# A change to a kernel

A Trainium2 kernel in raw Bass. Each change is traced through the code before it is run; then its result is given, and at the end why.

## The inputs

The reference program's inputs, by name, type and shape:

~~~text
x: float32 [12500, 64]
src: int32 [212500]
dst: int32 [212500]
edge_attr_32: float32 [212500, 32]
edge_type_200: int32 [212500]
L0_gnn_r: float32 [200, 64]
L0_gnn_W: float32 [64, 64]
L1_gnn_W1: float32 [64, 160]
L1_gnn_b1: float32 [64]
L1_gnn_W2: float32 [64, 64]
L1_gnn_b2: float32 [64]
L1_gnn_w_ih: float32 [192, 64]
L1_gnn_w_hh: float32 [192, 64]
L1_gnn_b_ih: float32 [192]
L1_gnn_b_hh: float32 [192]
L2_gnn_W1: float32 [64, 128]
L2_gnn_b1: float32 [128]
L2_gnn_W2: float32 [128, 64]
L2_gnn_b2: float32 [64]
L2_gnn_eps: float32 [1]
L3_gnn_W_l: float32 [64, 64]
L3_gnn_b_l: float32 [64]
L3_gnn_W_r: float32 [64, 64]
~~~

## The kernel

This version passes the check below. Parts that the changes do not touch are left out, as marked.

~~~python
from contextlib import ExitStack
import concourse.bass as bass
from concourse import mybir
ALU = mybir.AluOpType
ACT = mybir.ActivationFunctionType
AX_X = mybir.AxisListType.X
F32 = mybir.dt.float32
BF16 = mybir.dt.bfloat16
I32 = mybir.dt.int32
P = 128
N_NODES = 12500
N_EDGES = 212500
F = 64
EDGE_F = 32
HID = 128
J = 104
NP = J * P
JG = 4
GN = JG * P
# ... lines 20 to 22 left out
K = 8
ST = K * P
SUPERS = -(-N_EDGES // ST)
SUPERS += SUPERS % 2
HALF = SUPERS // 2
TILES = SUPERS * K
EP = TILES * P
PAD_NODE = N_NODES
PARTS = 3
PART_ROWS = NP + P
PACK = P
BASE_MAX = NP - P
EPS = 1e-5
RING = 4
# ... lines 37 to 43 stand in the diff
        eng.wait_ge(sem, value)
def first_then_loop(eng, n):
    yield 0
    with eng.Fori(1, n) as i:
        yield i
def gnn_kernel(nc, x_in, src_steps, src_singles, src_cols, dst_cols, edge_t, w0bd, w1ab, w1c, w2x, wihx, whx,
               w21, b21, w22, b22, eps_in, wl3, wr3b, out):
    with ExitStack() as ctx:
        def sb(c, name, shape, dt=F32):
            return c.enter_context(nc.sbuf_tensor(name, shape, dt))
        def psum(c, name, shape, dt=F32):
            return c.enter_context(nc.psum_tensor(name, shape, dt))
        def lasting_sem(name):
            return ctx.enter_context(nc.semaphore(name))
        stage_sems = []
        def sem(name):
            stage_sems.append(nc.alloc_semaphore(name=name))
            return stage_sems[-1]
# ... lines 62 to 65 left out
        u_tab = nc.dram_tensor("u_tab", [NP, F], F32).ap()
        a_tab = nc.dram_tensor("a_tab", [NP, F], F32).ap()
        b_tab = nc.dram_tensor("b_tab", [NP, F], F32).ap()
        h2_tab = nc.dram_tensor("h2_tab", [NP, F], F32).ap()
        h3_tab = nc.dram_tensor("h3_tab", [NP, F], F32).ap()
        parts_tab = nc.dram_tensor("parts_tab", [PARTS * PART_ROWS, F], F32).ap()
        parts = [parts_tab[k * PART_ROWS:(k + 1) * PART_ROWS, :] for k in range(PARTS)]
        cnt_tab = nc.dram_tensor("cnt_tab", [J, P], F32).ap()
        def by_node(tab):
            return tab[0:NP, :].rearrange("(j p) f -> p j f", p=P)
        x_nm = sb(ctx, "x_nm", [P, J, F])
        h_nm = sb(ctx, "h_nm", [P, J, F])
        acc_t = sb(ctx, "acc_t", [P, NP])
# ... lines 79 to 81 left out
        base_all = sb(ctx, "base_all", [P, SUPERS + 1])
        meta = sb(ctx, "meta", [1, SUPERS], I32)
        meta_lag = sb(ctx, "meta_lag", [1, SUPERS], I32)
        cumx = sb(ctx, "cumx", [1, SUPERS], I32)
# ... lines 86 to 104 left out
        def hold(eng, semaphore, value):
            if not (isinstance(value, int) and value <= 0):
                eng.wait_ge(semaphore, value)
                eng.sem_inc(passed, 1)
# ... lines 109 to 111 left out
        class Norm:
            def __init__(self, c, turn, smalls_before, bounds):
                self.sq = sb(c, f"sq_{turn}", [P, 2, J // 3, F])
                self.st = sb(c, f"st_{turn}", [P, 5, J])
                self.chunks_before = (turn - 1) * CHUNKS
# ... lines 117 to 122 left out
            def center(self, dve, c):
# ... lines 124 to 127 left out
                dve.tensor_tensor(h_nm[:, cc, :], x_nm[:, cc, :], st[:, 1, cc, None].to_broadcast([P, width, F]),
# ... lines 129 to 135 left out
            def rescale(self, dve, c):
# ... lines 137 to 140 left out
                dve.scalar_tensor_tensor(out=h_nm[:, cc, :], in0=h_nm[:, cc, :], scalar=0.0,
                                         in1=st[:, 1, cc, None].to_broadcast([P, width, F]), op0=ALU.max,
                                         op1=ALU.mult).then_inc(normed, 1)
            def square(self, act, c):
# ... lines 145 to 148 left out
                nc.scalar.activation(self.sq[:, c % 2, 0:cc.stop - cc.start, :], h_nm[:, cc, :],
# ... lines 150 to 154 left out
            def store(self, sp, table, stored_before):
                for c, cc in enumerate(self.chunks):
                    sp.wait_ge(normed, CHUNKS + self.chunks_before + c + 1)
                    sp.dma_start(by_node(table)[:, cc, :], h_nm[:, cc, :]).then_inc(table_stored, 16)
# ... lines 159 to 166 left out
        with ExitStack() as ph:
# ... lines 168 to 174 left out
            cols_i = sb(ph, "cols_i", [P, 2, TILES], I32)
            code_i = sb(ph, "code_i", [P, 2, TILES], I32)
# ... lines 177 to 180 left out
            iota_i = sb(ph, "iota_i", [P, P], I32)
            pidx_i = sb(ph, "pidx_i", [P, 1], I32)
# ... lines 183 to 185 left out
            range_p = sb(ph, "range_p", [P, 2, SUPERS])
            range_c = sb(ph, "range_c", [HALF, 2, 4])
            more_i = sb(ph, "more_i", [HALF, 2, 2], I32)
            rows = sb(ph, "rows", [1, 5, SUPERS])
# ... lines 190 to 197 left out
            src_in, dst_in, x_loaded, w_loaded, biases_in = (
                sem("src_in"), sem("dst_in"), sem("x_loaded"), sem("w_loaded"), sem("biases_in"))
            iotas, zeros_ready, zeroed, idents = sem("iotas"), sem("zeros_ready"), sem("zeroed"), sem("idents")
            prep, spare_row_ready = sem("prep"), sem("spare_row_ready")
            ranges_ready, ranges_turned, range_cols, ranges_spread = (
                sem("ranges_ready"), sem("ranges_turned"), sem("range_cols"), sem("ranges_spread"))
            los, his, counted = sem("los"), sem("his"), sem("counted")
            zero_ready, his_coded, deg_ready, deg_rooted = (
                sem("zero_ready"), sem("his_coded"), sem("deg_ready"), sem("deg_rooted"))
            srcf_ready, dstf_ready, tails_set, pool_coded = (
                sem("srcf_ready"), sem("dstf_ready"), sem("tails_set"), sem("pool_coded"))
            b2_negated, gate_folded, gate_kept = sem("b2_negated"), sem("gate_folded"), sem("gate_kept")
            summed, mean_ready, x_centered, x_squared, x_rooted = (
                sem("summed"), sem("mean_ready"), sem("x_centered"), sem("x_squared"), sem("x_rooted"))
            def stretch(eng, low, high):
# ... lines 213 to 215 left out
                with eng.Fori(low, high) as i:
                    yield i
            with nc.Block() as block:
                @block.sync
                def _(sp):
# ... lines 221 to 224 left out
                    for k in range(PARTS):
                        sp.dma_start(parts[k].rearrange("(p j) f -> p (j f)", p=P),
                                     acc_t[:, 0:(J + 1) * F]).then_inc(zeroed, 16)
                    for c, end in enumerate(ends):
                        cc = slice(ends[c - 1] if c else 0, end)
                        sp.wait_ge(normed, c + 1)
                        sp.dma_start(by_node(u_tab)[:, cc, :], h_nm[:, cc, :]).then_inc(table_stored, 16)
                    sp.wait_ge(zeroed, 16 * PARTS)
                @block.gpsimd
                def _(pool):
# ... lines 235 to 242 left out
                    pool.memset(base_all[:, SUPERS:SUPERS + 1], 0.0).then_inc(tails_set, 1)
# ... lines 244 to 257 left out
                def _(act):
# ... lines 259 to 265 left out
                    nc.scalar.activation(w2x_sb[0:F, F + 1:F + 2], w2x_sb[0:F, F:F + 1], ACT.Copy,
                                         scale=-1.0).then_inc(b2_negated, 1)
                    act.wait_ge(x_loaded, 16)
                    for j in range(J):
                        nc.scalar.activation(h_nm[:, j, :], x_nm[:, j, :], ACT.Copy,
                                             accum_out=stat[:, 0, j:j + 1]).then_inc(summed, 1)
                    act.wait_ge(summed, J)
                    nc.scalar.activation(stat[:, 1, :], stat[:, 0, :], ACT.Copy, scale=-1.0 / F).then_inc(mean_ready, 1)
                    act.wait_ge(mean_ready, 1)
                    for j in range(J):
                        nc.scalar.activation(h_nm[:, j, :], x_nm[:, j, :], ACT.Identity,
                                             bias=stat[:, 1, j:j + 1]).then_inc(x_centered, 1)
                    act.wait_ge(x_centered, J)
                    for j in range(J):
                        if j >= 4:
                            act.wait_ge(x_squared, j - 3)
                        nc.scalar.activation(dump[:, j % 4, :], h_nm[:, j, :], ACT.Square,
# ... lines 283 to 290 left out
                    nc.scalar.activation(wc_sb[:, :], ps_wc[0:F + 2, 0:4 * F], ACT.Copy).then_inc(gate_kept, 1)
                @block.vector
                def _(dve):
# ... lines 294 to 307 left out
                    def one_hots(low, high):
                        for i in stretch(dve, low, high):
                            for b in range(2):
                                u = 2 * i + b
                                tiles = bass.ds(u * UT, UT)
# ... lines 313 to 327 left out
                    dve.tensor_scalar(spare_row[:, :], pidx[:, :], float(NP), None, ALU.add).then_inc(spare_row_ready, 1)
# ... lines 329 to 363 left out
                    for c in range(2):
                        half = slice(c * HALF, (c + 1) * HALF)
                        step(dve.tensor_copy(base_all[:, half], ps_b[:, 0, c * P:c * P + HALF]))
                        step(dve.tensor_copy(rows[:, 0, half], ps_b[0:1, 1, c * P:c * P + HALF]))
                        step(dve.tensor_copy(meta[:, half], ps_b[0:1, 2, c * P:c * P + HALF]))
# ... lines 369 to 383 left out
                    for c, end in enumerate(ends):
                        first = ends[c - 1] if c else 0
                        dve.scalar_tensor_tensor(out=h_nm[:, first:end, :], in0=h_nm[:, first:end, :], scalar=0.0,
                                                 in1=stat[:, 4, first:end, None].to_broadcast([P, end - first, F]),
# ... lines 388 to 436 left out
        def window_parts_of(s, eng, table=meta):
            word = eng.value_load(table[0:1, bass.ds(s, 1)], min_val=0, max_val=BASE_MAX * PACK + PACK - 1)
            return word // PACK, word % PACK
        def window_parts(i, b, eng, table=meta):
# ... lines 441 to 447 left out
        with ExitStack() as ph:
# ... lines 449 to 456 left out
            row_at = sb(ph, "row_at", [P, 2, K], I32)
# ... lines 458 to 465 left out
            win_in = [sem(f"l0_win_in{b}") for b in range(2)]
            win_x, rel_f, rel_ready, dst_spread, src_spread = (
                sem(f"l0_{n}") for n in ("win_x", "rel_f", "rel_ready", "dst_spread", "src_spread"))
            hot_ready, same_ready, dup_ready, ndup_ready, small, at_ready = (
                sem(f"l0_{n}") for n in ("hot_ready", "same_ready", "dup_ready", "ndup_ready", "small", "at_ready"))
            earlier_set = sem("l0_earlier_set")
            relx_ready, dstx_spread, hotx_ready, msgx_done = (
                sem(f"l0_{n}") for n in ("relx_ready", "dstx_spread", "hotx_ready", "msgx_done"))
            msg_main, msg_done, msg_copied, tot_done, tot_copied = (
                sem(f"l0_{n}") for n in ("msg_main", "msg_done", "msg_copied", "tot_done", "tot_copied"))
            with nc.Block() as block:
                @block.sync
                def _(sp):
                    sp.wait_ge(table_stored, 16 * CHUNKS)
                    for i in first_then_loop(sp, HALF):
                        for b in range(2):
# ... lines 482 to 484 left out
                            sp.dma_start(u_win[:, b, :], u_tab[bass.ds(base, P), :]).then_inc(win_in[b], 16)
                            with sp.If(more > 0):
                                seen = before(sp, s)
                                with sp.Fori(0, more) as w:
                                    hold(sp, msg_main, s + 1)
                                    hold(sp, msgx_done, seen + w + 1)
                                    sp.dma_start(u_win[:, b, :],
                                                 u_tab[bass.ds(further(sp, base, w), P), :]).then_inc(win_x, 16)
                                    hold(sp, win_x, (seen + w + 1) * 16)
                @block.vector
                def _(dve):
                    def relate(b, s):
                        need(dve, dst_spread, s - 1)
                        dve.tensor_scalar(rel[:, b, :], dstf[:, bass.ds(s * K, K)], base_all[:, bass.ds(s, 1)], -1.0,
# ... lines 499 to 504 left out
                    for i in first_then_loop(dve, HALF):
                        for b in range(2):
                            s = 2 * i + b
                            tiles = bass.ds(s * K, K)
                            word = dve.value_load(meta[0:1, bass.ds(s, 1)], min_val=0, max_val=BASE_MAX * PACK + PACK - 1)
# ... lines 510 to 552 left out
                def _(pe):
                    def spread(b, s):
# ... lines 555 to 561 left out
                        for k in range(K):
                            for half, of_node in enumerate((src_lo, src_hi)):
                                last = pe.matmul(ps_src[:, k, :], of_node[:, bass.ds(s * K + k, 1)].to_broadcast([P, P]),
                                                 identb[:, :], start=(half == 0), stop=(half == 1))
# ... lines 566 to 576 left out
                    for i in first_then_loop(pe, HALF):
                        for b in range(2):
                            s = 2 * i + b
                            word = pe.value_load(meta[0:1, bass.ds(s, 1)], min_val=0, max_val=BASE_MAX * PACK + PACK - 1)
# ... lines 581 to 607 left out
                    sum_tile_sources(1, SUPERS - 1)
                @block.scalar
                def _(act):
                    def copy_total(b, s, i_of):
# ... lines 612 to 614 left out
                        nc.scalar.activation(total[:, b, :, :], ps_tot[:, :, :], ACT.Copy).then_inc(tot_copied, 1)
                    for i in first_then_loop(act, HALF):
                        for b in range(2):
# ... lines 618 to 622 left out
                            nc.scalar.activation(msg[:, b, :, :], ps_msg[:, b, :, :], ACT.Copy).then_inc(msg_copied, 1)
                    copy_total(1, SUPERS - 1, HALF - 1)
                @block.gpsimd
                def _(pool):
                    for i in first_then_loop(pool, HALF):
                        for b in range(2):
# ... lines 629 to 631 left out
                            for k in range(K):
# ... lines 633 to 636 left out
                                pool.indirect_dma_start(
                                    parts_tab[:, :], bass.IndirectOffsetOnAxis(ap=row_at[:, b, k:k + 1], axis=0),
# ... lines 639 to 644 left out
        with ExitStack() as ph:
# ... lines 646 to 660 left out
            pair_added, agg_ready, agg_turned, agg_t_ready, out_ready, upd_ready, x_updated = (
                sem(f"n0_{n}") for n in ("pair_added", "agg_ready", "agg_turned", "agg_t_ready", "out_ready", "upd_ready", "x_updated"))
            turned, turned_copied, ab_done, ab_copied = (
                sem(f"n0_{n}") for n in ("turned", "turned_copied", "ab_done", "ab_copied"))
            part_in = [sem(f"n0_part_in{c}") for c in range(CHUNKS)]
            ab_out = [sem(f"n0_ab_out{b}") for b in range(3)]
            def chunk_of(g):
                return sum(g >= e for e in ends)
            with nc.Block() as block:
                @block.sync
                def _(sp):
                    for c, cc in enumerate(norm.chunks):
                        for k in range(PARTS):
                            sp.dma_start(sums[k][:, cc, :], by_node(parts[k])[:, cc, :]).then_inc(part_in[c], 16)
                    for g in range(GROUPS):
                        sp.wait_ge(ab_copied, g + 1)
                        for end, tab in enumerate((a_tab, b_tab)):
                            rows_of = tab[g * GN:(g + 1) * GN, :].rearrange("(j p) f -> p j f", p=P)
                            sp.dma_start(rows_of, ab[:, g % 3, end, :, :]).then_inc(ab_out[g % 3], 16)
# ... lines 680 to 694 left out
                def _(dve):
# ... lines 696 to 700 left out
                    for g in range(GROUPS):
# ... lines 702 to 708 left out
                        for c, end in enumerate(ends[:-1]):
# ... lines 710 to 721 left out
                def _(pe):
# ... lines 723 to 739 left out
                    def turn_h(g):
# ... lines 741 to 743 left out
                        for q in range(2):
                            j = g * JG + 2 * q
                            last = pe.transpose(ps_ht[:, g % AB, q, :],
                                                h_nm[:, j:j + 2, :].rearrange("p a f -> p (a f)"), ident[:, :])
# ... lines 748 to 766 left out
                def _(act):
                    def keep_sum(g):
# ... lines 769 to 771 left out
                        nc.scalar.activation(agg_t[:, g % AB, :, :], ps_at[:, g % AB, 0:2, :],
                                             ACT.Copy).then_inc(agg_t_ready, 1)
                    def keep_h(g):
# ... lines 775 to 777 left out
                        nc.scalar.activation(h_t[:, g % AB, :, :], ps_ht[:, g % AB, 0:2, :],
                                             ACT.Copy).then_inc(turned_copied, 1)
                    def keep_ends(g):
# ... lines 781 to 783 left out
                        nc.scalar.activation(ab[:, g % 3, :, :, :].rearrange("p e (q c) f -> p q e (c f)", c=2),
                                             ps_ab[:, g % AB, :, :].rearrange("p q (e m) -> p q e m", e=2),
                                             ACT.Copy).then_inc(ab_copied, 1)
                    for t in range(GROUPS + LAG + 2):
# ... lines 788 to 790 left out
                            keep_h(t - LAG)
                        if t >= LAG + 2:
                            keep_ends(t - LAG - 2)
                        for c, end in enumerate(ends[:-1]):
                            if t == end + 1:
                                norm.square(act, c)
                            if t == end + 3:
                                norm.root(act, c)
                        if t == GROUPS:
# ... lines 800 to 812 stand in the diff
        end_stage()
        with ExitStack() as ph:
            idx = sb(ph, "idx1", [P, RING, K], I32)
            edge = sb(ph, "edge", [EDGE_F + 1, RING, ST])
            b_win = sb(ph, "b_win", [P, RING, F])
            a_rows = sb(ph, "a_rows", [P, RING, K, F])
            pre = sb(ph, "pre", [P, 2, K, F])
            rel = sb(ph, "rel1", [P, 2, K])
            relb = sb(ph, "relb1", [P, 2, K], BF16)
# ... lines 822 to 830 left out
            idx_in, win_in, edge_in, landed = ([sem(f"l1_{n}{r}") for r in range(RING)]
                                               for n in ("idx_in", "win_in", "edge_in", "landed"))
            iota_set, cleared, ones_ready, win_x, rel_f, rel_ready, dst_spread, hot_t_ready, hot_ready = (
                sem(f"l1_{n}") for n in ("iota_set", "cleared", "ones_ready", "win_x", "rel_f", "rel_ready", "dst_spread",
                                         "hot_t_ready", "hot_ready"))
            relx_ready, dstx_spread, hotx_ready, prex_done, segx_hot, segx_done = (
                sem(f"l1_{n}") for n in ("relx_ready", "dstx_spread", "hotx_ready", "prex_done", "segx_hot", "segx_done"))
            pre_main, pre_done, pre_added, act_ready, seg_main, acc_done = (
                sem(f"l1_{n}") for n in ("pre_main", "pre_done", "pre_added", "act_ready", "seg_main", "acc_done"))
            with nc.Block() as block:
                @block.sync
                def _(sp):
                    for i in first_then_loop(sp, TURNS):
                        for r in range(RING):
                            s = RING * i + r
                            base, more = window_parts_of(s, sp)
                            hold(sp, landed[r], LANDED * i)
                            sp.dma_start(idx[:, r, :], src_steps[bass.ds(s, 1), :, :].rearrange("s p k -> p (s k)")
                                         ).then_inc(idx_in[r], 16)
                            hold(sp, pre_done, s - RING + 1)
                            sp.dma_start(edge[:, r, :], edge_t[:, bass.ds(s * ST, ST)]).then_inc(edge_in[r], 16)
                            sp.dma_start(b_win[:, r, :], b_tab[bass.ds(base, P), :]).then_inc(win_in[r], 16)
                            with sp.If(more > 0):
                                seen = before(sp, s)
                                with sp.Fori(0, more) as w:
                                    hold(sp, pre_main, s + 1)
                                    hold(sp, prex_done, seen + w + 1)
                                    sp.dma_start(b_win[:, r, :],
                                                 b_tab[bass.ds(further(sp, base, w), P), :]).then_inc(win_x, 16)
                                    hold(sp, win_x, (seen + w + 1) * 16)
                @block.gpsimd
                def _(pool):
                    gather_rows(pool, idx, idx_in, a_tab, a_rows, landed, pre_added)
                @block.vector
                def _(dve):
# ... lines 866 to 874 left out
                    def relate(b, s):
                        need(dve, dst_spread, s - 1)
                        need(dve, hot_ready, s - 1)
                        dve.tensor_scalar(rel[:, b, :], dstf[:, bass.ds(s * K, K)], base_all[:, bass.ds(s, 1)], -1.0,
# ... lines 879 to 881 left out
                    def accumulate(b, s, base):
                        cols = acc_t[0:F + 1, bass.ds(base, P)]
# ... lines 884 to 886 left out
                    def further_sums(b, s):
                        base, more = window_parts_of(s, dve)
                        with dve.If(more > 0):
# ... lines 890 to 893 left out
                            with dve.Fori(0, more) as w:
# ... lines 895 to 899 left out
                                far = acc_t[0:F + 1, bass.ds(further(dve, base, w), P)]
# ... lines 901 to 903 left out
                    for i in first_then_loop(dve, TURNS):
                        for r in range(RING):
                            s = RING * i + r
# ... lines 907 to 917 left out
                            with dve.If(more > 0):
                                if not (isinstance(s, int) and s == 0):
                                    further_sums(1 - b, s - 1)
                                own_more = dve.value_load(meta[0:1, bass.ds(s, 1)], min_val=0,
                                                          max_val=BASE_MAX * PACK + PACK - 1) % PACK
# ... lines 923 to 942 left out
                            dve.wait_ge(landed[r], LANDED * i + LANDED)
                            dve.tensor_tensor(pre[:, b, :, :], ps_pre[:, b, :, :], a_rows[:, r, :, :],
                                              ALU.add).then_inc(pre_added, 1)
                    base, more = window_parts_of(SUPERS - 1, dve)
                    accumulate(1, SUPERS - 1, base)
                    further_sums(1, SUPERS - 1)
                @block.tensor
                def _(pe):
# ... lines 951 to 978 left out
                    for i in first_then_loop(pe, TURNS):
                        for r in range(RING):
                            s = RING * i + r
                            b = r % 2
                            last_base, more = window_parts_of(s, pe, meta_lag)
                            first = isinstance(s, int) and s == 0
# ... lines 985 to 989 left out
                            if not first:
# ... lines 991 to 997 left out
                            with pe.If(more > 0):
                                if not first:
# ... lines 1000 to 1019 left out
                    sum_by_node(1, SUPERS - 1)
                    further_sums(1, SUPERS - 1)
                @block.scalar
                def _(act):
                    act.wait_ge(ones_ready, 1)
                    for i in first_then_loop(act, TURNS):
                        for r in range(RING):
                            s = RING * i + r
# ... lines 1028 to 1031 left out
        with ExitStack() as ph:
# ... lines 1033 to 1045 left out
            cnt_out, cnt_back, cnt_turned, cnt_copied, cnt_max = (
                sem(f"n2_{n}") for n in ("cnt_out", "cnt_back", "cnt_turned", "cnt_copied", "cnt_max"))
            h_turned, h_t_ready, g_done, rz_ready, rh, pre_n, n_ready, d1, d2, d3, x_done = (
                sem(f"n2_{n}") for n in ("h_turned", "h_t_ready", "g_done", "rz_ready", "rh", "pre_n", "n_ready", "d1",
                                         "d2", "d3", "x_done"))
            with nc.Block() as block:
# ... lines 1052 to 1059 left out
                def _(pe):
                    def turn(g):
                        if g >= HBUF:
                            pe.wait_ge(h_t_ready, g - HBUF + 1)
                        for q in range(2):
                            j = g * JG + 2 * q
                            last = pe.transpose(ps_ht[:, g % HBUF, q, :],
                                                h_nm[:, j:j + 2, :].rearrange("p a f -> p (a f)"), ident[:, :])
                        last.then_inc(h_turned, 1)
                    turn(0)
                    for g in range(GROUPS):
                        if g + 1 < GROUPS:
                            turn(g + 1)
# ... lines 1073 to 1085 left out
                def _(act):
                    def keep_turned(g):
# ... lines 1088 to 1090 left out
                        nc.scalar.activation(h_t[:, g % HBUF, :, :], ps_ht[:, g % HBUF, 0:2, :],
                                             ACT.Copy).then_inc(h_t_ready, 1)
# ... lines 1093 to 1100 left out
                    for g in range(GROUPS):
# ... lines 1102 to 1110 left out
                        for c, end in enumerate(ends[:-1]):
# ... lines 1112 to 1119 left out
                    nc.scalar.activation(cnt_n[:, :], ps_ht[:, 0, 2, 0:J], ACT.Copy).then_inc(cnt_copied, 1)
                @block.gpsimd
                def _(pool):
                    for g in range(GROUPS):
# ... lines 1124 to 1128 left out
                        pool.tensor_tensor(mix[:, b, :, :], h_nm[:, cols, :], new[:, b, :, :], ALU.subtract).then_inc(d1, 1)
# ... lines 1130 to 1134 left out
                def _(dve):
# ... lines 1136 to 1140 left out
                    for g in range(GROUPS):
# ... lines 1142 to 1152 left out
                        for c, end in enumerate(ends[:-1]):
# ... lines 1154 to 1158 left out
                            if g == end + 4:
                                norm.rescale(dve, c)
                    update(GROUPS - 2)
                    update(GROUPS - 1)
                    dve.wait_ge(x_done, GROUPS)
                    norm.center(dve, CHUNKS - 1)
                    norm.variance(dve, CHUNKS - 1)
                    norm.rescale(dve, CHUNKS - 1)
                    dve.wait_ge(cnt_copied, 1)
# ... lines 1168 to 1185 stand in the diff
                ps_iota = psum(ph, f"ps_iota{layer}", [P, 4, P])
                h_pair = sb(ph, f"h_pair{layer}", [P, 2, F])
                ps_pair = psum(ph, f"ps_pair{layer}", [F, 4 * P])
                if layer == 2:
                    ps_bias = psum(ph, "ps_bias2", [P, 8, F])
                    bias_set, pair_staged, pair_turned, pair_added, bias_added = (
                        sem(f"l2_{n}") for n in ("bias_set", "pair_staged", "pair_turned", "pair_added", "bias_added"))
                if layer == 3:
                    h_pair_t = sb(ph, "h_pair_t3", [F + 1, 2 * P])
                    ps_own = psum(ph, "ps_own3", [P, 8, F])
                    ones_set, pair_staged, pair_turned, pair_t_ready, own_done, own_kept = (
                        sem(f"l3_{n}") for n in ("ones_set", "pair_staged", "pair_turned", "pair_t_ready", "own_done",
# ... lines 1198 to 1208 stand in the diff
                with nc.Block() as block:
# ... lines 1210 to 1235 stand in the diff
                            return dve.tensor_tensor(hot[:, b, :, :], ps_iota[:, 0:1, :].to_broadcast([P, K, P]),
                                                     offsets[:, :, None].to_broadcast([P, K, P]), ALU.is_equal)
                        dve.tensor_copy(ps_iota[:, 0, :], iotab[:, :]).then_inc(iota_set, 1)
                        if layer == 2:
                            dve.tensor_copy(ps_bias[:, 0, :], b22_sb[:, :]).then_inc(bias_set, 1)
                            dve.wait_ge(bias_set, 1)
                        def add_own(i):
                            pair = bass.ds(2 * i, 2)
                            hold(dve, bias_added, i)
                            dve.tensor_tensor(x_nm[:, pair, :], x_nm[:, pair, :],
                                              ps_bias[:, 0:1, :].to_broadcast([P, 2, F]), ALU.add).then_inc(bias_added, 1)
                            own = acc_t[0:F, bass.ds(i * 2 * P, 2 * P)]
                            hold(dve, acc_done, RING * i + 3)
                            hold(dve, pair_added, i)
                            hold(dve, pair_turned, i + 1)
                            dve.scalar_tensor_tensor(out=own, in0=ps_pair[:, 0:2 * P], scalar=eps1[0:F, 0:1], in1=own,
                                                     op0=ALU.mult, op1=ALU.add).then_inc(pair_added, 1)
                            dve.wait_ge(pair_added, i + 1)
                        if layer == 3:
                            dve.memset(h_pair_t[F:F + 1, :], 1.0).then_inc(ones_set, 1)
# ... lines 1256 to 1264 stand in the diff
                                dve.tensor_scalar(rel[:, :], dstf[:, bass.ds(s * K, K)], base_all[:, bass.ds(s, 1)],
                                                  None, ALU.subtract).then_inc(rel_ready, 1)
# ... lines 1267 to 1274 stand in the diff
                                dve.tensor_tensor(cols, cols, ps_seg[0:F, b, 0, :], ALU.add).then_inc(acc_done, 1)
                                with dve.If(more > 0):
                                    seen = before(dve, s)
                                    hold(dve, acc_done, s + 1)
                                    hold(dve, hot_ready, s + 1)
                                    with dve.Fori(0, more) as w:
                                        dve.tensor_scalar(rel[:, :], rel[:, :], -float(P), None, ALU.add)
                                        dve.drain()
                                        one_hots(b, rel).then_inc(segx_hot, 1)
                                        hold(dve, segx_done, seen + w + 1)
                                        far = acc_t[0:F, bass.ds(further(dve, base, w), P)]
                                        dve.tensor_tensor(far, far, ps_seg[0:F, b, 0, :], ALU.add)
                                        dve.drain()
                    if layer == 2:
# ... lines 1289 to 1321 stand in the diff
                            hold(pe, pair_staged, i + 1)
                            hold(pe, pair_added if layer == 2 else pair_t_ready, i)
                            for c in range(2):
                                last = pe.transpose(ps_pair[:, c * P:(c + 1) * P], h_pair[:, c, :], ident[:, :])
                            last.then_inc(pair_turned, 1)
                        def own_terms(i):
                            hold(pe, pair_t_ready, i + 1)
                            hold(pe, own_kept, i)
                            for c in range(2):
                                last = pe.matmul(ps_own[:, c, :], h_pair_t[:, c * P:(c + 1) * P], wr3_sb[:, :],
                                                 start=True, stop=True)
# ... lines 1333 to 1354 stand in the diff
                                for k in range(K):
                                    last = pe.matmul(ps_seg[0:F, b, 0, :], rows_of[:, r, k, :], hot[:, b, k, :],
                                                     start=(k == 0), stop=(k == K - 1))
                                last.then_inc(seg_main, 1)
                                with pe.If(more > 0):
                                    seen = before(pe, s)
                                    with pe.Fori(0, more) as w:
                                        hold(pe, segx_hot, seen + w + 1)
                                        for k in range(K):
                                            last = pe.matmul(ps_seg[0:F, b, 0, :], rows_of[:, r, k, :], hot[:, b, k, :],
                                                             start=(k == 0), stop=(k == K - 1))
                                        last.then_inc(segx_done, 1)
                                pe.drain().then_inc(seg_done, 1)
# ... lines 1368 to 1370 left out
        with ExitStack() as ph:
# ... lines 1372 to 1377 left out
            hid_done, hid_ready, out_ready, x_done = (
                sem(f"n3_{n}") for n in ("hid_done", "hid_ready", "out_ready", "x_done"))
            with nc.Block() as block:
# ... lines 1381 to 1400 left out
                def _(act):
                    for g in range(GROUPS):
# ... lines 1403 to 1407 left out
                        for c, end in enumerate(ends[:-1]):
# ... lines 1409 to 1415 left out
                def _(dve):
                    for g in range(GROUPS):
# ... lines 1418 to 1421 left out
                        for c, end in enumerate(ends[:-1]):
# ... lines 1423 to 1439 left out
        with ExitStack() as ph:
# ... lines 1441 to 1446 left out
            l_done, meaned, summed, x_done, stored = (
                sem(f"n4_{n}") for n in ("l_done", "meaned", "summed", "x_done", "stored"))
            with nc.Block() as block:
# ... lines 1450 to 1477 left out
                def _(pool):
                    for g in range(NG):
                        cols = slice(g * GB, (g + 1) * GB)
                        pool.wait_ge(meaned, g + 1)
                        pool.tensor_tensor(lin[:, g % LIN, :, :], lin[:, g % LIN, :, :], h_nm[:, cols, :],
                                           ALU.add).then_inc(summed, 1)
                @block.sync
                def _(sp):
                    first = 0
                    for end in ends:
                        cc = slice(first * GB, end * GB)
                        sp.wait_ge(x_done, end)
                        sp.dma_start(by_node(out)[:, cc, :], x_nm[:, cc, :]).then_inc(stored, 16)
                        first = end
                    sp.wait_ge(stored, 16 * len(ends))
def _laid_out(v, np):
    def f32(shape):
        return np.zeros(shape, np.float32)
    x = f32((NP, F))
# ... lines 1497 to 1524 left out
    return {
        "x_in": x,
        "src_steps": ids["src"].reshape(SUPERS, K, P).transpose(0, 2, 1),
        "src_singles": ids["src"].reshape(TURNS, RING * K, P)[:, RING * K - 1, :].reshape(1, TURNS * P),
# ... lines 1529 to 1545 left out
def kernel(**inputs):
# ... lines 1547 to 1552 left out
    aps = {n: nc.dram_tensor(n, a.shape, mybir.dt.from_np(a.dtype), kind="ExternalInput").ap()
           for n, a in arrays.items()}
    aps["out"] = nc.dram_tensor("out", (NP, F), F32, kind="ExternalOutput").ap()
# ... lines 1556 to 1558 left out
~~~

## The check

Each version is built for the chip and then run in the instruction-level simulator with its race detector on. The run must end, and the outputs must be finite and agree with the reference within bounds. A version can fail by a data race, a semaphore race, a deadlock, NaN or inf, wrong values, a read of memory that it has not written, or a refusal by the build. The simulator fills memory that was never written with NaN and refuses most reads of bytes that still belong to an earlier tile. The race detector takes semaphore waits and drains, with what follows from them, as order. Queue order serves between TensorE's matmuls and transposes, except in the row-tile case below; on another engine it does not order a compute instruction's write after an earlier compute instruction's read, whatever the distance. It also counts as data races, when nothing orders them, two engines on one PSUM bank and 32-partition quadrant, reads included; two matmuls from different row tiles of one tiling mode into one bank and quadrant; and two Pool instructions in which different Q7 cores both read or both write the same 16 partitions, the cores being counted from each operand's start partition. A wait on an engine's compute instruction covers its earlier compute instructions. Most reads of SBUF or PSUM bytes last written under another tensor's name are refused, padding included.

## Change 1, to the kernel above

~~~diff
--- before.py
+++ after.py
@@ -37,7 +37,9 @@
 TURNS = SUPERS // RING
 LANDED = 16 * K
 SINGLE = 8
-assert SUPERS % RING == 0
+SLOTS = 2 * RING
+ROUNDS = SUPERS // SLOTS
+assert SUPERS % SLOTS == 0
 assert GROUPS % 2 == 0 and J % CHUNKS == 0 and PAD_NODE + P <= NP <= PACK * P and HALF <= P
 def need(eng, sem, value):
     if not (isinstance(value, int) and value <= 0):
@@ -800,13 +802,13 @@
                             norm.square(act, CHUNKS - 1)
                         if t == GROUPS + 2:
                             norm.root(act, CHUNKS - 1)
-        def gather_rows(pool, idx, idx_in, table, dest, landed, used, last_tiles=K):
-            for i in first_then_loop(pool, TURNS):
-                for r in range(RING):
-                    s = RING * i + r
-                    hold(pool, used, s - RING + 1)
+        def gather_rows(pool, idx, idx_in, table, dest, landed, used, ring=RING, last_tiles=K):
+            for i in first_then_loop(pool, SUPERS // ring):
+                for r in range(ring):
+                    s = ring * i + r
+                    hold(pool, used, s - ring + 1)
                     hold(pool, idx_in[r], 16 * i + 16)
-                    for k in range(last_tiles if r == RING - 1 else K):
+                    for k in range(last_tiles if r % RING == RING - 1 else K):
                         pool.indirect_dma_start(
                             dest[:, r, k, :], None, table[:, :],
                             bass.IndirectOffsetOnAxis(ap=idx[:, r, k:k + 1], axis=0)).then_inc(landed[r], 16)
@@ -1168,18 +1170,18 @@
                     dve.tensor_scalar(rcnt[:, :], cnt_n[:, :], -1.0, 1.0, ALU.add, ALU.max).then_inc(cnt_max, 1)
                     dve.wait_ge(cnt_max, 1)
                     dve.reciprocal(rcnt[:, :], rcnt[:, :]).then_inc(cnt_max, 1)
-        def single_rows(eng, kind, wanted, table, dest, at, i, parts, in_place):
+        def single_rows(eng, kind, wanted, table, dest, slot, turn, parts, in_place):
             for first in range(parts.start, parts.stop, SINGLE):
                 _, nodes = nc.values_load_multi_w_load_instructions(
-                    wanted[0:1, bass.ds(i * P + first, SINGLE)], engines=[kind], min_val=0, max_val=NP - 1,
+                    wanted[0:1, bass.ds(turn * P + first, SINGLE)], engines=[kind], min_val=0, max_val=NP - 1,
                     skip_runtime_bounds_check_because="identifiers of nodes are smaller than the table")
                 for p, node in enumerate(nodes):
-                    eng.dma_start(dest[first + p:first + p + 1, RING - 1, K - 1, :],
-                                  table[bass.ds(node, 1), :]).then_inc(in_place[at], 16)
+                    eng.dma_start(dest[first + p:first + p + 1, slot, K - 1, :],
+                                  table[bass.ds(node, 1), :]).then_inc(in_place, 16)
         def edge_sums(layer, table):
             with ExitStack() as ph:
-                idx = sb(ph, f"idx{layer}", [P, RING, K], I32)
-                rows_of = sb(ph, f"h_rows{layer}", [P, RING, K, F])
+                idx = sb(ph, f"idx{layer}", [P, SLOTS, K], I32)
+                rows_of = sb(ph, f"h_rows{layer}", [P, SLOTS, K, F])
                 rel = sb(ph, f"rel{layer}", [P, K])
                 hot = sb(ph, f"hot{layer}", [P, 2, K, P])
                 ps_seg = psum(ph, f"ps_seg{layer}", [P, 2, 4, P])
@@ -1198,11 +1200,11 @@
                                                  "own_kept"))
                 wanted = sb(ph, f"wanted{layer}", [1, TURNS * P], I32)
                 wanted_in = sem(f"l{layer}_wanted_in")
-                single_in = [sem(f"l{layer}_single_in{q}") for q in range(5)]
+                single_in = [[sem(f"l{layer}_single_in{half}_{q}") for q in range(5)] for half in range(2)]
                 sp_parts = (slice(0, 24), slice(24, 48), slice(48, 64))
                 act_parts = (slice(64, 96), slice(96, P))
-                idx_in = [sem(f"l{layer}_idx_in{r}") for r in range(RING)]
-                landed = [sem(f"l{layer}_landed{r}") for r in range(RING)]
+                idx_in = [sem(f"l{layer}_idx_in{r}") for r in range(SLOTS)]
+                landed = [sem(f"l{layer}_landed{r}") for r in range(SLOTS)]
                 cleared, iota_set, rel_ready, hot_ready, seg_main, seg_done, acc_done, segx_hot, segx_done = (
                     sem(f"l{layer}_{n}") for n in ("cleared", "iota_set", "rel_ready", "hot_ready", "seg_main",
                                                    "seg_done", "acc_done", "segx_hot", "segx_done"))
@@ -1210,26 +1212,28 @@
                     @block.sync
                     def _(sp):
                         def load_index(i, r):
-                            hold(sp, landed[r], (LANDED - 16 * (r == RING - 1)) * i)
-                            sp.dma_start(idx[:, r, :], src_steps[bass.ds(RING * i + r, 1), :, :].rearrange("s p k -> p (s k)")
+                            hold(sp, landed[r], (LANDED - 16 * (r % RING == RING - 1)) * i)
+                            sp.dma_start(idx[:, r, :], src_steps[bass.ds(SLOTS * i + r, 1), :, :].rearrange("s p k -> p (s k)")
                                          ).then_inc(idx_in[r], 16)
-                        for i in first_then_loop(sp, TURNS):
+                        for i in first_then_loop(sp, ROUNDS):
                             first = isinstance(i, int)
                             if first:
-                                for r in range(RING):
+                                for r in range(SLOTS):
                                     load_index(i, r)
                                 sp.dma_start(wanted[:, :], src_singles).then_inc(wanted_in, 16)
                                 sp.wait_ge(wanted_in, 16)
-                            for r in range(RING):
-                                if r == 0:
-                                    hold(sp, seg_done, RING * i)
+                            for r in range(SLOTS):
+                                half, q = r // RING, r % RING
                                 if not first:
                                     load_index(i, r)
-                                if r < len(sp_parts):
-                                    single_rows(sp, mybir.EngineType.SP, wanted, table, rows_of, r, i, sp_parts[r], single_in)
+                                if q == 0:
+                                    hold(sp, seg_done, SLOTS * i + RING * half - RING)
+                                if q < len(sp_parts):
+                                    single_rows(sp, mybir.EngineType.SP, wanted, table, rows_of, RING * half + RING - 1,
+                                                2 * i + half, sp_parts[q], single_in[half][q])
                     @block.gpsimd
                     def _(pool):
-                        gather_rows(pool, idx, idx_in, table, rows_of, landed, seg_done, K - 1)
+                        gather_rows(pool, idx, idx_in, table, rows_of, landed, seg_done, SLOTS, K - 1)
                     @block.vector
                     def _(dve):
                         def one_hots(b, offsets):
@@ -1256,9 +1260,9 @@
                         dve.memset(acc_t[:, :], 0.0).then_inc(cleared, 1)
                         dve.wait_ge(iota_set, 1)
                         dve.wait_ge(cleared, 1)
-                        for i in first_then_loop(dve, TURNS):
-                            for r in range(RING):
-                                s = RING * i + r
+                        for i in first_then_loop(dve, ROUNDS):
+                            for r in range(SLOTS):
+                                s = SLOTS * i + r
                                 b = r % 2
                                 base, more = window_parts_of(s, dve)
                                 hold(dve, hot_ready, s)
@@ -1267,8 +1271,8 @@
                                 hold(dve, seg_done, s - 1)
                                 hold(dve, rel_ready, s + 1)
                                 one_hots(b, rel).then_inc(hot_ready, 1)
-                                if layer == 2 and r == 3:
-                                    add_own(i)
+                                if layer == 2 and r % RING == 3:
+                                    add_own(2 * i + r // RING)
                                 cols = acc_t[0:F, bass.ds(base, P)]
                                 hold(dve, acc_done, s)
                                 hold(dve, seg_main, s + 1)
@@ -1289,33 +1293,37 @@
                         @block.scalar
                         def _(act):
                             act.wait_ge(wanted_in, 16)
-                            for i in first_then_loop(act, TURNS):
-                                hold(act, pair_turned, i)
-                                nc.scalar.activation(h_pair[:, :, :], h_nm[:, bass.ds(2 * i, 2), :],
-                                                     ACT.Copy).then_inc(pair_staged, 1)
-                                hold(act, seg_done, RING * i)
-                                for q, at in enumerate(act_parts):
-                                    single_rows(act, mybir.EngineType.Activation, wanted, table, rows_of, 3 + q, i, at,
-                                                single_in)
+                            for i in first_then_loop(act, ROUNDS):
+                                for half in range(2):
+                                    turn = 2 * i + half
+                                    hold(act, pair_turned, turn)
+                                    nc.scalar.activation(h_pair[:, :, :], h_nm[:, bass.ds(2 * turn, 2), :],
+                                                         ACT.Copy).then_inc(pair_staged, 1)
+                                    hold(act, seg_done, RING * turn - RING)
+                                    for q, at in enumerate(act_parts):
+                                        single_rows(act, mybir.EngineType.Activation, wanted, table, rows_of,
+                                                    RING * half + RING - 1, turn, at, single_in[half][3 + q])
                     if layer == 3:
                         @block.scalar
                         def _(act):
                             act.wait_ge(wanted_in, 16)
-                            for i in first_then_loop(act, TURNS):
-                                pair = bass.ds(2 * i, 2)
-                                hold(act, pair_turned, i)
-                                nc.scalar.activation(h_pair[:, :, :], h_nm[:, pair, :], ACT.Copy).then_inc(pair_staged, 1)
-                                hold(act, seg_done, RING * i)
-                                single_rows(act, mybir.EngineType.Activation, wanted, table, rows_of, 3, i, act_parts[0],
-                                            single_in)
-                                hold(act, pair_turned, i + 1)
-                                hold(act, own_done, i)
-                                nc.scalar.activation(h_pair_t[0:F, :], ps_pair[:, 0:2 * P],
-                                                     ACT.Copy).then_inc(pair_t_ready, 1)
-                                single_rows(act, mybir.EngineType.Activation, wanted, table, rows_of, 4, i, act_parts[1],
-                                            single_in)
-                                hold(act, own_done, i + 1)
-                                nc.scalar.activation(h_nm[:, pair, :], ps_own[:, 0:2, :], ACT.Copy).then_inc(own_kept, 1)
+                            for i in first_then_loop(act, ROUNDS):
+                                for half in range(2):
+                                    turn = 2 * i + half
+                                    pair = bass.ds(2 * turn, 2)
+                                    hold(act, pair_turned, turn)
+                                    nc.scalar.activation(h_pair[:, :, :], h_nm[:, pair, :], ACT.Copy).then_inc(pair_staged, 1)
+                                    hold(act, seg_done, RING * turn - RING)
+                                    single_rows(act, mybir.EngineType.Activation, wanted, table, rows_of,
+                                                RING * half + RING - 1, turn, act_parts[0], single_in[half][3])
+                                    hold(act, pair_turned, turn + 1)
+                                    hold(act, own_done, turn)
+                                    nc.scalar.activation(h_pair_t[0:F, :], ps_pair[:, 0:2 * P],
+                                                         ACT.Copy).then_inc(pair_t_ready, 1)
+                                    single_rows(act, mybir.EngineType.Activation, wanted, table, rows_of,
+                                                RING * half + RING - 1, turn, act_parts[1], single_in[half][4])
+                                    hold(act, own_done, turn + 1)
+                                    nc.scalar.activation(h_nm[:, pair, :], ps_own[:, 0:2, :], ACT.Copy).then_inc(own_kept, 1)
                     @block.tensor
                     def _(pe):
                         def turn_pair(i):
@@ -1333,22 +1341,23 @@
                             last.then_inc(own_done, 1)
                         if layer == 3:
                             pe.wait_ge(ones_set, 1)
-                        for i in first_then_loop(pe, TURNS):
-                            for r in range(RING):
-                                if r == 1:
-                                    turn_pair(i)
-                                if layer == 3 and r == 3:
-                                    own_terms(i)
-                                s = RING * i + r
+                        for i in first_then_loop(pe, ROUNDS):
+                            for r in range(SLOTS):
+                                turn = 2 * i + r // RING
+                                if r % RING == 1:
+                                    turn_pair(turn)
+                                if layer == 3 and r % RING == 3:
+                                    own_terms(turn)
+                                s = SLOTS * i + r
                                 b = r % 2
                                 word = pe.value_load(meta[0:1, bass.ds(s, 1)], min_val=0, max_val=BASE_MAX * PACK + PACK - 1)
                                 more = word % PACK
                                 pe.wait_ge(hot_ready, s + 1)
                                 need(pe, acc_done, s - 1)
-                                if r == RING - 1:
+                                if r % RING == RING - 1:
                                     for q, at in enumerate(sp_parts + act_parts):
                                         many = 16 * (at.stop - at.start)
-                                        hold(pe, single_in[q], many * i + many)
+                                        hold(pe, single_in[r // RING][q], many * i + many)
                                     hold(pe, landed[r], (LANDED - 16) * i + LANDED - 16)
                                 else:
                                     hold(pe, landed[r], LANDED * i + LANDED)
~~~

### Trace

1. Hunks in order.
   - Constants: `SLOTS = 2 * RING`, `ROUNDS = SUPERS // SLOTS`, and a stricter assert.
   - `gather_rows`: a `ring` parameter before `last_tiles`, and the short last slot chosen by `r % RING`.
   - `single_rows`: takes `slot`, `turn` and one semaphore instead of an index.
   - `edge_sums` storage: `idx` and `rows_of` get 8 slots, `single_in` becomes 2 x 5, `idx_in` and `landed` get 8 entries.
   - sync: index loads and single rows over 8 slots; `seg_done` hold lowered by RING for half 0, moved after `load_index`.
   - gpsimd: passes `SLOTS, K - 1`.
   - vector: 8 steps a round; `add_own(2 * i + r // RING)`.
   - scalar, layers 2 and 3: two turns a round, `seg_done` hold at `RING * turn - RING`.
   - tensor: 8 steps a round, with `turn` for the pair work.

2. Numbers. ST = 1024; 212500/1024 rounds up to 208, which is even. TURNS = 52, SLOTS = 8, ROUNDS = 26, and 26 x 8 = 208, so the assert holds. Turns 2i+half run 0..51, so `bass.ds(2 * turn, 2)` ends at column 104 = J, and `wanted` is read up to 51*128+127 = 6655 of 6656 elements.

3. Does the other caller of `gather_rows` still get its old arguments? Layer 1 passes seven, ending in `pre_added`; `ring` is then 4 and `last_tiles` is K. It runs 52 rounds, holds `s - 3`, and gathers 8 tiles in every slot: identical to before. In `edge_sums` the call is `landed, seg_done, SLOTS, K - 1`, so ring = 8 and last_tiles = 7, in the right positions.

4. Slots of `rows_of`, gather side. Step s uses slot s % 8. Pool holds `seg_done` at s-7: in round 0 these are at most 0 and skipped; step 8 waits for 1, step 207 for 200. `seg_done` rises from `pe.drain().then_inc(seg_done, 1)` after step s-8's matmuls, the further-window ones included. The write therefore follows the last read of the slot.

5. Single rows. Turn t belongs to step 4t+3, whose slot is 4*(t%2)+3 = `RING * half + RING - 1`. Its previous user is step 4(t-2)+3 = 4t-5, so `seg_done` must be at least 4t-4. Sync holds `SLOTS * i + RING * half - RING` = 4t-4; scalar holds `RING * turn - RING`, the same. For turns 0 and 1 the values are -4 and 0, skipped rightly because slots 3 and 7 are fresh. Turn 2 waits 4, turn 3 waits 8, turn 51 waits 200. Sync holds only at q == 0, but parts 1 and 2 are issued later by that same engine after its wait. Lowering the hold is exactly compensated by the extra slot.

6. Can increments of turn t+1 meet the wait meant for turn t, now that two turns are in flight? Turn t uses `single_in[t % 2]`, and turn t+1 the other half. Turn t+2 increments the same one only after `seg_done` reaches 4t+4, and step 4t+3 had to pass `hold(pe, single_in[r // RING][q], many * i + many)` for every q. Part 0 gives 24 x 16 = 384 per round, total 9984 after 26; scalar parts give 512, total 13312. Each is incremented once per round, matching i. The split by half is what excludes the mixing.

7. `landed` and `idx_in`. Slots 3 and 7 gain 112 a round; the others gain 128. The tensor engine waits 112i+112 or 128i+128, and sync waits 112i or 128i before overwriting `idx`. Gathers of round i need `idx_in[r]` at 16i+16, which follows that load, so no later gather can fill the earlier count. Moving `load_index` ahead of the `seg_done` hold removes an order that `idx` does not need: its reader is the gather, and `landed` reports its completion. Per the Trainium skill's DMA page, only the full count of 16 per DMA tells that data landed; every wait here uses the full sum.

8. Are bytes read before being written? Tile K-1 of slots 3 and 7 gets parts 0-24-48-64-96-128, all 128 partitions. Tiles 0..6 come from gathers, which cover tiles disjoint from the singles. Slot 7 is read first at step 7, after `single_in[1]` and `landed[7]`. No other reader of the enlarged tensors is printed.

9. Deadlock, round 0. Sync loads 8 index slots, then `wanted`, then issues turns 0 and 1 unheld. Scalar (layer 2) stages turn 0 and issues its singles, then waits `pair_turned` 1, given by step 1. Steps 0..3 complete, scalar issues turn 1, steps 4..7 complete.
   Round 1: sync loads slot 0 after step 0 landed, waits `seg_done` 4, and at r = 4 waits 8. Steps up to 7 need only work already issued, so both pass. Pool step 12 needs index load (1,4), issued before the hold at 8. In round 25 the hold of 200 needs steps up to 199, whose singles (turn 49) were issued earlier. The chain closes by induction.

10. Layer 3 scalar. Turn t issues part 3, waits `pair_turned` t+1 from step 4t+1 (which needs no singles of turn t), writes `h_pair_t`, issues part 4, then waits `own_done` t+1. The tensor engine runs `own_terms(turn)` before step 4t+3's `single_in` waits, and needs `own_kept` only at t. No cycle. `h_pair` is rewritten only after `pair_turned` reaches turn, and `h_nm` only after `own_done` reaches turn+1, as the printed holds say; dropping four counts from `seg_done` loosens neither.

11. Vector and tensor numbering. 8 is even, so `b = r % 2` still equals s % 2 for `hot` and `ps_seg`. `add_own(turn)` waits `acc_done` 4*turn+3, which equals s at r % 4 == 3 and lies before that step's own accumulation, so it is reachable. Its `pair_turned` turn+1 comes from step 4*turn+1. PSUM tensors do not grow.

12. Space. `rows_of` grows by 8192 bytes and `idx` by 128. The printed parts of this phase come to about 53 KiB beside about 107 KiB of printed lasting tensors; the left-out lasting tensors prevent a total, though ample room remains out of the about 208 KiB the Trainium skill's SBUF page allows. Semaphores grow by 13 to about 42 for the stage, against the 256 on the core, of which some are reserved, with `end_stage` left out. The loop body also holds twice the loaded node values; register allocation is not printed, and each batch is used at once.

13. Weighing. No fault follows from the printed lines. The riskiest new access is the single-row write into slot 3 or 7 two turns ahead; it is closed by `hold(act, seg_done, RING * turn - RING)`, its sync twin and the per-half `single_in`. The remaining risk is a builder limit on space, registers or semaphores. The forecast is that the version passes.

Verdict before the run: it passes the check (chance of passing: 86 in 100).

### Result

The version passed the check. It also gave the right result on a Trainium2 chip.

## Why change 1 passed

A near version failed with a semaphore race:

~~~text
SemaphoreRace: SP (I-8872) increments semaphore 130:l2_single_in0 from 384 to 400 and is not ordered after PE (I-14444)'s wait for it >= 384, which can be met by SP (I-8416) (incremented it to 16), SP (I-8421) (incremented it to 32), SP (I-8426) (incremented it to 48), SP (I-8431) (incremented it to 64), SP (I-8436) (incremented it to 80), SP (I-8441) (incremented it to 96), SP (I-8446) (incremented it to 112), SP (I-8451) (incremented it to 128), SP (I-8473) (incremented it to 144), SP (I-8478) (incremented it to 160), SP (I-8483) (incremented it to 176), SP (I-8488) (incremented it to 192), SP (I-8493) (incremented it to 208), SP (I-8498) (incremented it to 224), SP (I-8503) (incremented i [cut]
~~~

From that version to this one:

~~~diff
--- before.py
+++ after.py
@@ -1201,5 +1201,5 @@
                 wanted = sb(ph, f"wanted{layer}", [1, TURNS * P], I32)
                 wanted_in = sem(f"l{layer}_wanted_in")
-                single_in = [sem(f"l{layer}_single_in{q}") for q in range(5)]
+                single_in = [[sem(f"l{layer}_single_in{half}_{q}") for q in range(5)] for half in range(2)]
                 sp_parts = (slice(0, 24), slice(24, 48), slice(48, 64))
                 act_parts = (slice(64, 96), slice(96, P))
@@ -1231,5 +1231,5 @@
                                 if q < len(sp_parts):
                                     single_rows(sp, mybir.EngineType.SP, wanted, table, rows_of, RING * half + RING - 1,
-                                                2 * i + half, sp_parts[q], single_in[q])
+                                                2 * i + half, sp_parts[q], single_in[half][q])
                     @block.gpsimd
                     def _(pool):
@@ -1303,5 +1303,5 @@
                                     for q, at in enumerate(act_parts):
                                         single_rows(act, mybir.EngineType.Activation, wanted, table, rows_of,
-                                                    RING * half + RING - 1, turn, at, single_in[3 + q])
+                                                    RING * half + RING - 1, turn, at, single_in[half][3 + q])
                     if layer == 3:
                         @block.scalar
@@ -1316,5 +1316,5 @@
                                     hold(act, seg_done, RING * turn - RING)
                                     single_rows(act, mybir.EngineType.Activation, wanted, table, rows_of,
-                                                RING * half + RING - 1, turn, act_parts[0], single_in[3])
+                                                RING * half + RING - 1, turn, act_parts[0], single_in[half][3])
                                     hold(act, pair_turned, turn + 1)
                                     hold(act, own_done, turn)
@@ -1322,5 +1322,5 @@
                                                          ACT.Copy).then_inc(pair_t_ready, 1)
                                     single_rows(act, mybir.EngineType.Activation, wanted, table, rows_of,
-                                                RING * half + RING - 1, turn, act_parts[1], single_in[4])
+                                                RING * half + RING - 1, turn, act_parts[1], single_in[half][4])
                                     hold(act, own_done, turn + 1)
                                     nc.scalar.activation(h_nm[:, pair, :], ps_own[:, 0:2, :], ACT.Copy).then_inc(own_kept, 1)
@@ -1358,5 +1358,5 @@
                                     for q, at in enumerate(sp_parts + act_parts):
                                         many = 16 * (at.stop - at.start)
-                                        hold(pe, single_in[q], many * turn + many)
+                                        hold(pe, single_in[r // RING][q], many * i + many)
                                     hold(pe, landed[r], (LANDED - 16) * i + LANDED - 16)
                                 else:
~~~

The riskiest spot is the tensor engine's wait for single rows, because the change lowers the `seg_done` hold to `RING * turn - RING` (on sync `SLOTS * i + RING * half - RING`). Turn 1 is held at 0, so its row DMAs may be in flight together with turn 0's.

`single_in[half][q]` keeps this right. Turns 0 and 1 count on different semaphores, and turn 2, which returns to half 0, is held until `seg_done` is 4. That count follows step 3, which has already passed its 384 wait.

The near version had one `single_in[q]` for both halves and waited for `many * turn + many`. Part 0 gives 24 × 16 = 384 per turn. In the message, SP I-8872 raises `l2_single_in0` from 384 to 400, the 25th increment and so turn 1's first, and is not ordered after PE I-14444's wait for 384. An early turn 1 completion could stand in for a late turn 0 one. The lines for the scalar engine's parts have the same form; the message does not name them, so a race there is likely.

The rule comes from the message and from the Trainium skill's DMA page: batches of DMAs that are in flight together but waited for separately need their own semaphores, since a later batch's completions can fill an earlier one's count. Before change 1, `hold(sp, seg_done, RING * i)` kept turns apart.

The trace in hindsight. The forecast was right. Step 6 decided it: it asked whether turn t+1 can meet turn t's wait and closed that with the split by half and the 4t+4 hold; the near version's message confirms the need for the split. Step 5 supplied the hold values 4, 8 and 200, which recount. Step 1 names the lowered `seg_done` hold on sync for half 0 only; counted per turn, half 1's falls by RING too, as step 5 has it.

Step 12 is false in one number: "about 53 KiB" is 53,024 bytes for layer 3, which is 51.8 KiB; its conclusion stands. Step 12 also rested on left-out lasting tensors, on `end_stage` and on unprinted register allocation. The pass settles those builder doubts for this version, and the chip run gave the right result.

To carry over. When a ring is deepened so that two turns of DMAs may be in flight, check that each semaphore they raise is split per turn in flight, or that a hold keeps the later turn's issue after the earlier turn's wait or after the completions that this wait counts.
